# A change to a kernel

A Trainium2 kernel in raw Bass. Each change is traced through the code before it is run; then its result is given, and at the end why.

## The inputs

From the reference program:

~~~python
kernel_name = 'mk_xattn_ffn_d1_seqx_r8_e438d3'
~~~

The reference program's inputs, by name, type and shape:

~~~text
x: float32 [64, 64, 128]
ctx_1024: float32 [64, 64, 128]
mask_BxS2_ff1: float32 [64, 64]
L0_xattn_Wq: float32 [128, 128]
L0_xattn_bq: float32 [128]
L0_xattn_Wk: float32 [128, 128]
L0_xattn_bk: float32 [128]
L0_xattn_Wv: float32 [128, 128]
L0_xattn_bv: float32 [128]
L0_xattn_Wo: float32 [128, 128]
L0_xattn_bo: float32 [128]
L0_ffn_gate_w: float32 [128, 8]
L0_ffn_c_fc: float32 [8, 128, 512]
L0_ffn_fc_bias: float32 [8, 1, 512]
L0_ffn_c_proj: float32 [8, 512, 128]
L0_ffn_proj_bias: float32 [8, 1, 128]
~~~

## The kernel

This version passes the check below. Parts that the changes do not touch are left out, as marked.

~~~python
from contextlib import ExitStack
import concourse.bass as bass
import numpy as np
from concourse import mybir
F32 = mybir.dt.float32
F32R = mybir.dt.float32r
BF16 = mybir.dt.bfloat16
I32 = mybir.dt.int32
U32 = mybir.dt.uint32
ALU = mybir.AluOpType
ACT = mybir.ActivationFunctionType
AX = mybir.AxisListType
P = 128
TG = 4
NOWHERE = 1.0e6
EPS = 1e-5
def wait_before(engine, sem, value, met):
    if not isinstance(value, int):
        value = engine.compute_val(value)
    engine.wait_ge(met, 1)
    engine.wait_ge(sem, value)
def wait_later(engine, sem, value):
    if not isinstance(value, int) or value > 0:
        engine.wait_ge(sem, value)
class Chain:
    def __init__(self, engine, sem, per, turn):
        self.engine, self.sem, self.per, self.base, self.k = engine, sem, per, turn * per, 0
    def step(self, instruction):
        self.k += 1
        instruction.then_inc(self.sem, 1)
        self.engine.wait_ge(self.sem, self.base + self.k)
    def mark(self, instruction):
        self.k += 1
        instruction.then_inc(self.sem, 1)
    def end(self):
        assert self.k == self.per, (self.k, self.per)
def xattn_moe(nc, x, ctx_in, mask, wq, bq, wk, bk, wv, bv, wo, bo, gate_w, c_fc, fc_bias, c_proj, proj_bias, out):
    B, S, D = x.shape
    E, _, HID = c_fc.shape
    N = B * S
    H, DH = 16, D // 16
    PAIRS = H // 2
    GROUPS = N // (TG * P)
    TILES = N // P
    BG = TG * P // S
    TOK = TG * P
    CAP = int(1.25 * N * 2 / E)
    J = CAP // P
    HC = HID // P
    LINE = 2 * N
    ROW = D + 3
    SCALE = float(np.float32(1.0) / np.sqrt(np.float32(DH)))
    LOOPS = (GROUPS - 2) // 2
# ... lines 54 to 57 left out
    lines = nc.dram_tensor("lines", [E * LINE, ROW], F32, kind="Internal").ap()
    lines_fill = lines.rearrange("(e l) r -> e l r", e=E)[:, N:N + CAP, :].rearrange("e (p j) r -> p e (j r)", p=P)
    out_rows = out.rearrange("b s d -> (b s) d")
    with ExitStack() as stack:
        def sb(name, shape, dt=F32):
            return stack.enter_context(nc.sbuf_tensor(name, shape, dt))
        def sem(name):
            return stack.enter_context(nc.semaphore(name))
        bank = [stack.enter_context(nc.psum_tensor(f"bank{i}", [P, 512], F32)) for i in range(8)]
        score_bank, pt_bank, r_bank, o_bank, misc_a, misc_b = bank[0:2], bank[2], bank[3], bank[4:6], bank[6], bank[7]
# ... lines 68 to 70 left out
        before = sb("before", [P, P], BF16)
# ... lines 72 to 102 left out
        xT = sb("xT", [P, TOK])
        cT = sb("cT", [P, TOK])
# ... lines 105 to 110 left out
        total = sb("total", [P, 4, PAIRS])
        recip = sb("recip", [P, 4, PAIRS])
        half_rows = sb("half_rows", [P, 2, DH])
        recip_rows = [sb(f"recip_rows{i}", [P, PAIRS, 2, DH]) for i in range(2)]
        pT = [sb(f"pT{i}", [P, 512]) for i in range(2)]
        rT = sb("rT", [P, 512])
        o_mul = sb("o_mul", [P, 4, 2, S])
        oT = [sb(f"oT{i}", [P, TOK]) for i in range(2)]
        row = [sb(f"row{i}", [P, TG, ROW]) for i in range(2)]
        rows_at = [sb(f"rows_at{i}", [P, TG, 2], I32) for i in range(2)]
        stats2 = sb("stats2", [P, TG, 6])
        aggr2 = sb("aggr2", [P, TG, 2])
        rstd2 = sb("rstd2", [P, 4, TG])
        x2T = sb("x2T", [P, TOK])
        logits = sb("logits", [P, TG, E])
# ... lines 126 to 130 left out
        place = sb("place", [P, TG, 2, E])
# ... lines 132 to 147 left out
        fill = xs[0]
        names = """w_loaded small_loaded x_loaded0 x_loaded ctx_loaded0 ctx_loaded1 k_placed0 k_placed1 mask_placed stats_done ones_made
            consts_made fill_made filled setup v_bias_done out_bias_done heads_made inverted ln1_step rstd1_half rstd1_done rstd2_half centred
            xn_done xT_done cT_done k_done q_done v_done attn_done x2T_done logits_done ranks_done bias_done ffn_loaded keys_cleared0 keys_cleared1 values_cleared
            xT_copied cT_copied k_copied q_copied v_copied x2T_copied biased
            scores_done top_done shifted exp_done sum_step recip_done probsT_done probsT_copied
            heads_done recipT_copied o_step res_done ln2_step rstd2_done row_done
            route_step chosen_done gap_exp place_step scattered0 scattered1
            window_step start_done xs_loaded0 xs_loaded1 fc_loaded0 fc_loaded1 pj_loaded0 pj_loaded1
            xsT_done xsT_step xsT_split fc_step fc_split up_done gelu_done down_done slot_step y_done y_step y_scattered0 y_scattered1
            stored""".split()
        s = {n: sem(n) for n in names}
        x_loaded0, ln1_step = s["x_loaded0"], s["ln1_step"]
        ctx_loaded, k_placed = [s["ctx_loaded0"], s["ctx_loaded1"]], [s["k_placed0"], s["k_placed1"]]
        scattered, xs_loaded = [s["scattered0"], s["scattered1"]], [s["xs_loaded0"], s["xs_loaded1"]]
        fc_loaded, pj_loaded = [s["fc_loaded0"], s["fc_loaded1"]], [s["pj_loaded0"], s["pj_loaded1"]]
        y_scattered = [s["y_scattered0"], s["y_scattered1"]]
        AHEAD = 2
        LN1_STEPS, LN2_STEPS, ROUTE_STEPS, PLACE_STEPS, WINDOW_STEPS, SLOT_STEPS = 7, 8, 11, 7, 6, 6
        MIDDLE = dict(logits=0, choose=1, exp_gap=2, cT=0, xT=1, k=1, q=2, join1=2, attn=3, v=4, residual=5, ranks=5,
                      place=6, join0=6, normalise2=6, x2T=7)
        LAST = dict(logits=0, choose=1, exp_gap=2, ranks=1, place=2, join1=1, attn=2, residual=4, normalise2=5, x2T=5,
                    join0=6, logits1=6, choose1=7, ranks1=7)
        def groups(engine, body):
            body(0, 0, 0, True, False)
            body(1, 0, 1, False, False)
            with engine.Fori(1, GROUPS // 2 - 1) as i:
                body(2 * i, i, 0, False, False)
                body(2 * i + 1, i, 1, False, False)
            body(GROUPS - 2, GROUPS // 2 - 1, 0, False, False)
            body(GROUPS - 1, GROUPS // 2 - 1, 1, False, True)
        def experts(engine, body):
            body(0, 0, 0, False)
            body(1, 0, 1, False)
            with engine.Fori(1, E // 2 - 1) as i:
                body(2 * i, i, 0, False)
                body(2 * i + 1, i, 1, False)
            body(E - 2, E // 2 - 1, 0, False)
            body(E - 1, E // 2 - 1, 1, True)
        block = stack.enter_context(nc.Block())
        @block.sync
        def _(sp):
            def load_ctx(g, par):
                sp.dma_start(ctx_s[par][:, :, :], ctx_v[:, bass.ds(g * TG, TG), :]).then_inc(ctx_loaded[par], 16)
            def store_residual(g):
                wait_before(sp, s["res_done"], g + 1, s["consts_made"])
                sp.dma_start(out_v[:, bass.ds(g * TG, TG), :], res[:, bass.ds(g * TG, TG), :]).then_inc(s["stored"], 16)
            def place_keys(g, par):
                wait_before(sp, s["k_copied"], g + 1, s["consts_made"])
                for pair in range(PAIRS):
                    r = slice(2 * DH * pair, 2 * DH * (pair + 1))
                    sp.dma_start(k_blk[par][r, pair, :], kT[r, :]).then_inc(k_placed[par], 16)
# ... lines 200 to 205 left out
            sp.dma_start(fc_b[:, :], fc_bias).then_inc(s["ffn_loaded"], 16)
            sp.dma_start(pj_b[:, :, :], proj_bias.rearrange("e a d -> a e d").to_broadcast([P, E, D])).then_inc(s["ffn_loaded"], 16)
            sp.wait_ge(s["setup"], 4)
            sp.wait_ge(s["consts_made"], 1)
# ... lines 210 to 212 left out
            place_keys(0, 0)
            def body(g, half, par, first, last):
                if not (last or first):
                    wait_before(sp, s["cT_done"], g, s["consts_made"])
                    load_ctx(g + 1, 1 - par)
                if not last:
                    if not first:
                        wait_before(sp, s["scores_done"], BG * g, s["consts_made"])
                    place_keys(g + 1, 1 - par)
                if not first:
                    store_residual(g - 1)
            groups(sp, body)
            store_residual(GROUPS - 1)
            def load_weights(e, par):
                sp.dma_start(fc_s[par][:, :], c_fc.rearrange("e d h -> d e h")[:, bass.ds(e, 1), :].rearrange("d e h -> d (e h)")
                             ).then_inc(fc_loaded[par], 16)
                sp.dma_start(pj_s[par][:, :, :], c_proj.rearrange("e (c p) d -> p e c d", p=P)[:, bass.ds(e, 1), :, :]
                             .rearrange("p e c d -> p (e c) d")).then_inc(pj_loaded[par], 16)
            def window_start(e):
                return sp.value_load(start_i[0:1, bass.ds(e, 1)], min_val=0, max_val=E * LINE - CAP)
            def load_window(par, start):
                sp.dma_start(xs[par][:, :, :].rearrange("p j r -> p (j r)"),
                             lines[bass.ds(start, CAP), :].rearrange("(p j) r -> p (j r)", p=P)).then_inc(xs_loaded[par], 16)
# ... lines 236 to 253 left out
        def _(pool):
# ... lines 255 to 265 left out
            def rstd(variance, half, out_, n, gate, done):
                pool.tensor_tensor(half, variance, eps_t[:, 0:n], ALU.add).then_inc(s["rstd1_half"], 1)
                pool.wait_ge(s["rstd1_half"], gate)
                pool.tensor_tensor(out_, half, half_t[:, 0:n], ALU.pow).then_inc(done, 1)
            def normalise1(g, par, loop=True):
                wait_later(pool, s["xT_done"], g - 1)
                x_g = res[:, bass.ds(g * TG, TG), :]
                m, q = (a[:, bass.ds(g * TG, TG)].rearrange("p (t b) -> p t b", b=1).to_broadcast([P, TG, D]) for a in (mean1, rstd1))
                pool.tensor_tensor(xn[par][:, :, :], x_g, m, ALU.subtract).then_inc(s["centred"], 1)
                pool.wait_ge(s["centred"], g)
                pool.tensor_tensor(xn[par][:, :, :], xn[par][:, :, :], q, ALU.mult).then_inc(s["xn_done"], 1)
            def bias_residual(g, read=False):
                if not read:
                    wait_before(pool, s["centred"], g, s["consts_made"])
                r = res[:, bass.ds(g * TG, TG), :]
                pool.tensor_tensor(r, r, out_bias[:, :].rearrange("p (a d) -> p a d", a=1).to_broadcast([P, TG, D]), ALU.add).then_inc(s["biased"], 1)
            pool.wait_ge(ln1_step, LN1_STEPS)
            rstd(ln[:, 1, 0:TG], ln[:, 2, 0:TG], ln[:, 3, 0:TG], TG, 1, s["rstd1_done"])
# ... lines 284 to 302 left out
            for e in range(E):
                pool.dma_start(lines_fill[:, e, :], fill[:, :, :].rearrange("p j r -> p (j r)")).then_inc(s["filled"], 16)
            def route(g, half, par, tiles=range(TG)):
                wait_before(pool, s["place_step"], PLACE_STEPS * (g + 1), s["consts_made"])
                for t in tiles:
                    for k in range(2):
                        pool.indirect_dma_start(
                            lines, bass.IndirectOffsetOnAxis(ap=rows_at[par][:, t, k:k + 1], axis=0), row[par][:, t, :], None,
                            bounds_check=E * LINE - 1, oob_is_err=False).then_inc(scattered[par], 16)
            def power2(g):
                pool.wait_ge(s["ln2_step"], LN2_STEPS * (g + 1))
                wait_later(pool, s["row_done"], g)
                pool.tensor_tensor(rstd2[:, 2, :], aggr2[:, :, 0], minus_t[:, :], ALU.mult)
                rstd(aggr2[:, :, 1], rstd2[:, 0, :], rstd2[:, 1, :], TG, g + 3, s["rstd2_half"])
                pool.wait_ge(s["rstd2_half"], g + 1)
                pool.tensor_tensor(rstd2[:, 3, :], rstd2[:, 1, :], rstd2[:, 2, :], ALU.mult).then_inc(s["rstd2_done"], 1)
            pool.wait_ge(s["out_bias_done"], 2)
            pool.wait_ge(s["xn_done"], 1)
            bias_residual(0, True)
            bias_residual(1)
            def body(g, half, par, first, last):
                if not (isinstance(g, int) and g + 2 >= GROUPS):
                    normalise1(g + 2, par)
                    bias_residual(g + 2)
                if isinstance(g, int) and g == 1:
                    pool.wait_ge(s["filled"], 16 * E)
                if last:
                    route(g - 2, half - 1, par)
                if not first:
                    power2(g - 1)
                if not (last or isinstance(g, int) and g < 2):
                    route(g - 2, half - 1, par)
            groups(pool, body)
            route(GROUPS - 2, 0, 0, range(0, TG // 2))
            power2(GROUPS - 1)
            route(GROUPS - 2, 0, 0, range(TG // 2, TG))
            route(GROUPS - 1, 0, 1)
            def scatter(e, half, par, last):
                pool.wait_ge(s["slot_step"], SLOT_STEPS * (e + 1))
                wait_later(pool, y_scattered[1 - par], 16 * J * (half + par))
                for j in range(J):
                    if j % 4 == 0:
                        wait_before(pool, s["y_done"], 3 * e + j // 4 + 1, s["consts_made"])
                    pool.indirect_dma_start(
                        out_rows, bass.IndirectOffsetOnAxis(ap=y_at[par][:, j:j + 1], axis=0), y_s[par][:, j, :], None,
                        bounds_check=N - 1, oob_is_err=False, compute_op=ALU.add).then_inc(y_scattered[par], 16)
            pool.wait_ge(s["stored"], 16 * GROUPS)
            experts(pool, scatter)
            for par in range(2):
                pool.wait_ge(y_scattered[par], 16 * J * E // 2)
        @block.scalar
        def _(act):
            for i, b_ in enumerate((bq, bk, bv)):
                act.dma_start(cols[:, i:i + 1], b_.rearrange("(p a) -> p a", a=1)).then_inc(s["small_loaded"], 16)
            act.dma_start(mask_in[:, :], mask).then_inc(s["small_loaded"], 16)
            act.dma_start(bo_b[:, :], bo.rearrange("(a d) -> a d", a=1).to_broadcast([P, D])).then_inc(s["small_loaded"], 16)
            act.dma_start(gate_s[:, :], gate_w).then_inc(s["small_loaded"], 16)
            def copy(dst, src, done, **bias):
                act.activation(dst, src, ACT.Identity, **bias).then_inc(done, 1)
            def copy_cT(g):
                act.wait_ge(s["cT_done"], g + 1)
                wait_later(act, s["v_done"], g)
                copy(cT[:, :], misc_a[:, :], s["cT_copied"])
            def copy_xT(g):
                act.wait_ge(s["xT_done"], g + 1)
                wait_later(act, s["q_done"], g)
                copy(xT[:, :], misc_b[:, :], s["xT_copied"])
            def copy_k(g, half, par):
                act.wait_ge(s["k_done"], g + 1)
                wait_later(act, k_placed[1 - par], 16 * PAIRS * (half if par == 0 else half + 1))
                copy(kT[:, :], misc_a[:, :], s["k_copied"], bias=cols[:, 1:2])
            def copy_q(g, par):
                act.wait_ge(s["q_done"], g + 1)
                for h2 in range(2):
                    copy(q_blk[par][:, :, h2, :], misc_a[:, :].rearrange("p (b q) -> p b q", b=BG), s["q_copied"],
                         bias=q_bias[:, h2:h2 + 1], scale=q_scale[:, h2:h2 + 1])
            def copy_v(g, par):
                act.wait_ge(s["v_done"], g + 1)
                for pp in range(2):
                    r = slice(S * pp, S * (pp + 1))
                    copy(v_blk[par][r, :, :, pp, :].rearrange("k b j c -> k (b j) c"),
                         misc_a[r, :].rearrange("k (a c) -> k a c", c=2 * DH), s["v_copied"])
            def exp(n, k):
                act.wait_ge(s["shifted"], n + 1)
                act.activation(probs[k % 4][:, :, :], probs[k % 4][:, :, :], ACT.Exp).then_inc(s["exp_done"], 1)
            def copy_probsT(n, b, first):
                act.wait_ge(s["probsT_done"], n + 1)
                if not (first and b < 2):
                    act.wait_ge(s["heads_done"], n - 1)
                copy(pT[b % 2][:, :], pt_bank[:, :], s["probsT_copied"])
            def copy_recipT(quad, first):
                act.wait_ge(s["heads_done"], 4 * (quad + 1))
                if not first:
                    act.wait_ge(s["o_step"], 2 * quad)
                copy(rT[:, :], r_bank[:, :], s["recipT_copied"])
            def copy_x2T(g):
                act.wait_ge(s["x2T_done"], g + 1)
                wait_later(act, s["logits_done"], g)
                copy(x2T[:, :], misc_a[:, :], s["x2T_copied"])
            def normalise2(g, half, par):
                act.wait_ge(s["rstd2_done"], g + 1)
                wait_later(act, scattered[par], 16 * 2 * TG * half)
                for t in range(TG):
                    last = act.activation(row[par][:, t, 0:D], res[:, bass.ds(g * TG + t, 1), :].rearrange("p a d -> p (a d)"),
                                          ACT.Identity, bias=rstd2[:, 3, t:t + 1], scale=rstd2[:, 1, t:t + 1])
                last.then_inc(s["row_done"], 1)
            def exp_gap(g):
                act.wait_ge(s["chosen_done"], g + 1)
                act.activation(gap[:, 1, :], gap[:, 0, :], ACT.Exp).then_inc(s["gap_exp"], 1)
# ... lines 412 to 419 left out
            for n in range(AHEAD):
                exp(n, n)
            def body(g, half, par, first, last):
                for b in range(BG):
                    n = BG * g + b
                    at = LAST if last else MIDDLE
                    copy_probsT(n, b, first)
                    if b == 1 and not first:
                        copy_recipT(2 * g - 1, False)
                    if b == 5:
                        copy_recipT(2 * g, first)
                    if b == at["exp_gap"] and not (isinstance(g, int) and g < 2):
                        exp_gap(g - 2)
                    if not (last and b >= BG - AHEAD):
                        exp(n + AHEAD, b + AHEAD)
                    if not last:
                        if b == at["cT"]:
                            copy_cT(g + 1)
                        if b == at["xT"]:
                            copy_xT(g + 1)
                        if b == at["k"]:
                            copy_k(g + 1, half if par == 0 else half + 1, 1 - par)
                        if b == at["q"]:
                            copy_q(g + 1, 1 - par)
                        if b == at["v"]:
                            copy_v(g + 1, 1 - par)
                    if not first:
                        if b == at["normalise2"]:
                            normalise2(g - 1, half if par == 1 else half - 1, 1 - par)
                        if b == at["x2T"]:
                            copy_x2T(g - 1)
# ... lines 451 to 457 left out
            def gelus(e, half, par, last):
                act.wait_ge(s["bias_done"], e + 1)
                for c in range(HC):
                    for i, (a, b) in enumerate(((0, 512), (512, 1024), (1024, CAP))):
                        act.wait_ge(s["up_done"], 3 * HC * e + 3 * c + i + 1)
                        act.activation(hT[:, c, a:b], bank[(3 * c + i) % 4][:, 0:b - a], ACT.Gelu,
                                       bias=fc_e[par][:, c:c + 1]).then_inc(s["gelu_done"], 1)
            experts(act, gelus)
        @block.vector
        def _(dve):
            v = nc.vector
            v.memset(mask_rows[:, :, :], 0.0).then_inc(s["setup"], 1)
            def ln1(t0, t1, turn):
                ch = Chain(dve, ln1_step, LN1_STEPS, turn)
                m, var, tmp = ln[:, 0, t0:t1], ln[:, 1, t0:t1], ln[:, 2, t0:t1]
                st = stats[:, t0:t1, :]
                ch.step(v.tensor_tensor(m, st[:, :, 1], st[:, :, 4], ALU.add))
                ch.step(v.tensor_scalar(m, m, 0.5, None, ALU.mult))
                ch.step(v.tensor_tensor(tmp, st[:, :, 1], m, ALU.subtract))
                ch.step(v.tensor_tensor(tmp, tmp, tmp, ALU.mult))
                ch.step(v.tensor_tensor(var, st[:, :, 2], st[:, :, 5], ALU.add))
                ch.step(v.tensor_scalar(var, var, 1.0 / D, None, ALU.mult))
                ch.step(v.tensor_tensor(var, var, tmp, ALU.add))
                ch.end()
# ... lines 482 to 494 left out
            dve.wait_ge(s["out_bias_done"], 1)
            v.tensor_scalar(q_scale[:, :], q_scale[:, :], SCALE, None, ALU.mult).then_inc(s["setup"], 1)
            dve.wait_ge(s["setup"], 2)
            dve.wait_ge(s["small_loaded"], 16 * 6)
            v.tensor_scalar(q_bias[:, :], q_scale[:, :], cols[:, 0:1], None, ALU.mult).then_inc(s["setup"], 1)
            mch = Chain(dve, s["window_step"], 6, 0)
            mch.step(v.tensor_scalar(mask_f[:, 0, :], mask_in[:, :], -1.0, 1.0, ALU.mult, ALU.add))
# ... lines 502 to 509 left out
            v.memset(three_ones[0:3, :], 1.0).then_inc(s["ones_made"], 1)
            v.memset(half_rows[:, :, :], 0.0).then_inc(s["heads_made"], 1)
            dve.wait_ge(s["heads_made"], 1)
            for h2 in range(2):
                v.memset(half_rows[S * h2:S * (h2 + 1), h2, :], 1.0).then_inc(s["heads_made"], 1)
            dve.wait_ge(s["heads_made"], 3)
            dve.wait_ge(s["x_loaded"], 16)
# ... lines 517 to 520 left out
            dve.wait_ge(s["attn_done"], 1)
            v.tensor_tensor(out_bias[:, :], misc_b[:, 0:D], bo_b[:, :], ALU.add).then_inc(s["out_bias_done"], 1)
            def top_of(n, k):
                dve.wait_ge(s["scores_done"], n + 1)
                sc = score_bank[k % 2][:, :].rearrange("p (a k) -> p a k", k=S)
                v.reduce_max(top[:, k % 4, :], sc, AX.X).then_inc(s["top_done"], 1)
            def shift(n, k):
                sc = score_bank[k % 2][:, :].rearrange("p (a k) -> p a k", k=S)
                wait_later(dve, s["probsT_done"], n - 3)
                dve.wait_ge(s["top_done"], n + 1)
                v.tensor_tensor(probs[k % 4][:, :, :], sc,
                                top[:, k % 4, :].rearrange("p (a b) -> p a b", b=1).to_broadcast([P, PAIRS, S]),
                                ALU.subtract).then_inc(s["shifted"], 1)
            def sums(n, k):
                dve.wait_ge(s["exp_done"], n + 1)
                v.reduce_sum(total[:, k % 4, :], probs[k % 4][:, :, :], AX.X).then_inc(s["sum_step"], 1)
            def invert(n, k):
                dve.wait_ge(s["sum_step"], n + 1)
                v.reciprocal(recip[:, k % 4, :], total[:, k % 4, :]).then_inc(s["inverted"], 1)
            def spread(n, k):
                wait_later(dve, s["heads_done"], n - 1)
                dve.wait_ge(s["inverted"], n + 1)
                v.tensor_tensor(recip_rows[k % 2][:, :, :, :].rearrange("p a h c -> p a (h c)"),
                                recip[:, k % 4, :].rearrange("p (a b) -> p a b", b=1).to_broadcast([P, PAIRS, 2 * DH]),
                                half_rows[:, :, :].rearrange("p (b h) c -> p b (h c)", b=1).to_broadcast([P, PAIRS, 2 * DH]),
                                ALU.mult).then_inc(s["recip_done"], 1)
            def join_heads(quad, par, q2):
                dve.wait_ge(s["recipT_copied"], quad + 1)
                v.tensor_tensor(o_mul[:, :, :, :].rearrange("p b h q -> p (b h q)"), o_bank[q2][:, :], rT[:, :], ALU.mult).then_inc(s["o_step"], 1)
                dve.wait_ge(s["o_step"], 2 * quad + 1)
                v.tensor_tensor(oT[par][:, q2 * 256:(q2 + 1) * 256].rearrange("p (b q) -> p b q", b=4),
                                o_mul[:, :, 0, :], o_mul[:, :, 1, :], ALU.add).then_inc(s["o_step"], 1)
            def residual(g):
                dve.wait_ge(s["attn_done"], g + 2)
                dve.wait_ge(s["biased"], g + 1)
                r = res[:, bass.ds(g * TG, TG), :]
                v.tensor_tensor(r, misc_b[:, :].rearrange("p (t d) -> p t d", t=TG), r, ALU.add).then_inc(s["res_done"], 1)
                wait_before(dve, s["res_done"], g + 1, s["setup"])
                ch = Chain(dve, s["ln2_step"], LN2_STEPS, g)
                for t in range(TG):
                    ch.mark(v.bn_stats(stats2[:, t, :], res[:, bass.ds(g * TG + t, 1), :].rearrange("p a d -> p (a d)")))
                wait_before(dve, s["ln2_step"], ch.base + TG, s["setup"])
                for t in range(TG):
                    ch.mark(v.bn_aggr(aggr2[:, t, :], stats2[:, t, :]))
                ch.end()
            def choose(g):
                dve.wait_ge(s["logits_done"], g + 1)
                ch = Chain(dve, s["route_step"], ROUTE_STEPS, g)
                ch.mark(v.tensor_copy(logits[:, :, :].rearrange("p t e -> p (t e)"), misc_b[:, 0:TG * E]))
                wait_before(dve, s["route_step"], ch.base + 1, s["setup"])
                for t in range(TG):
                    ch.mark(v.max(best[:, t, :], logits[:, t, :]))
                wait_before(dve, s["route_step"], ch.base + 1 + TG, s["setup"])
                for t in range(TG):
                    ch.mark(v.max_index(best_at[:, t, :], best[:, t, :], logits[:, t, :]))
                dve.wait_ge(s["route_step"], ch.base + 1 + 2 * TG)
                wait_later(dve, s["ranks_done"], g)
                ch.step(v.tensor_tensor(chosen[:, :, :, :],
                                        best_at[:, :, 0:2].rearrange("p t (k a) -> p t k a", a=1).to_broadcast([P, TG, 2, E]),
                                        iota8[:, :].rearrange("p (a b e) -> p a b e", a=1, b=1).to_broadcast([P, TG, 2, E]), ALU.is_equal))
                v.tensor_tensor(gap[:, 0, :], best[:, :, 1], best[:, :, 0], ALU.subtract).then_inc(s["chosen_done"], 1)
                ch.mark(v.tensor_tensor(signed[:, :, :, :].rearrange("p t k e -> p t (k e)"), chosen[:, :, :, :].rearrange("p t k e -> p t (k e)"),
                                        sign[:, :, :].rearrange("p k e -> p (k e)").rearrange("p (a c) -> p a c", a=1).to_broadcast([P, TG, 2 * E]), ALU.mult))
                ch.end()
            def place_rows(g, half, par):
                dve.wait_ge(s["ranks_done"], g + 1)
                ch = Chain(dve, s["place_step"], PLACE_STEPS, g)
                nr = next_row[:, :, :].rearrange("p k e -> p (k e)")
                ch.step(v.tensor_tensor(place[:, :, :, :].rearrange("p t k e -> p t (k e)"),
                                        misc_b[:, 0:TG * 2 * E].rearrange("p (t c) -> p t c", t=TG),
                                        nr.rearrange("p (a c) -> p a c", a=1).to_broadcast([P, TG, 2 * E]), ALU.add))
                ch.step(v.tensor_tensor(place[:, :, :, :], place[:, :, :, :], chosen[:, :, :, :], ALU.mult))
                ch.step(v.reduce_sum(place_f[:, :, :], place[:, :, :, :], AX.X))
                v.tensor_copy(rows_at[par][:, :, :], place_f[:, :, :])
                ch.mark(v.tensor_tensor(nr, misc_b[:, TG * 2 * E:(TG + 1) * 2 * E], nr, ALU.add))
                dve.wait_ge(s["gap_exp"], g + 1)
                ch.step(v.tensor_scalar(gap[:, 2, :], gap[:, 1, :], 1.0, None, ALU.add))
                ch.step(v.reciprocal(row[par][:, :, D], gap[:, 2, :]))
                v.tensor_copy(row[par][:, :, D + 2], number[:, bass.ds(g * TG, TG)])
                ch.mark(v.tensor_tensor(row[par][:, :, D + 1], row[par][:, :, D], gap[:, 1, :], ALU.mult))
                ch.end()
# ... lines 602 to 604 left out
            def body(g, half, par, first, last):
                for b in range(BG):
                    n = BG * g + b
                    at = LAST if last else MIDDLE
                    more = not (last and b >= BG - AHEAD)
                    late = not (isinstance(g, int) and g < 2)
                    if more:
                        top_of(n + AHEAD, b + AHEAD)
                    if not (first and b == 0):
                        spread(n - 1, b + BG - 1)
                    if b == at["residual"] and not first:
                        residual(g - 1)
                    sums(n, b)
                    if more:
                        shift(n + AHEAD, b + AHEAD)
                    invert(n, b)
                    if b == at["choose"] and late:
                        choose(g - 2)
                    if b == at["place"] and late:
                        place_rows(g - 2, half - 1, par)
                    if b == at["join1"] and not first:
                        join_heads(2 * g - 1, 1 - par, 1)
                    if b == at["join0"]:
                        join_heads(2 * g, par, 0)
                    if last and b == at["choose1"]:
                        choose(g - 1)
            groups(dve, body)
            spread(BG * GROUPS - 1, BG - 1)
            place_rows(GROUPS - 2, 0, 0)
            join_heads(2 * GROUPS - 1, 1, 1)
            residual(GROUPS - 1)
            choose(GROUPS - 1)
            place_rows(GROUPS - 1, 0, 1)
            wch = Chain(dve, s["window_step"], WINDOW_STEPS, 1)
            wch.step(v.tensor_scalar(first_f[:, :], middle[:, :], -float(CAP), None, ALU.add))
            wch.step(v.tensor_scalar(n_all[:, :], next_row[:, 0, :], 1.0, None, ALU.add))
# ... lines 641 to 646 left out
            def split_weights(e, half, par):
                high, low = (part[:, :] for part in fc_r[par])
                dve.wait_ge(fc_loaded[par], 16 * (half + 1))
                v.tensor_copy(high, fc_s[par][:, :]).then_inc(s["fc_step"], 1)
                v.tensor_copy(fc_e[par][:, :], fc_b[:, bass.ds(e * HC, HC)]).then_inc(s["bias_done"], 1)
                dve.wait_ge(s["fc_step"], e + 1)
                v.tensor_tensor(low, fc_s[par][:, :], high, ALU.subtract).then_inc(s["fc_split"], 1)
            def split_tokens(e, par, i):
                a, b = 512 * i, min(512 * (i + 1), CAP)
                high, low = (part[:, a:b] for part in xsT[par])
                dve.wait_ge(s["xsT_done"], 3 * e + i + 1)
                wait_later(dve, s["up_done"], 3 * HC * (e - 1))
                v.tensor_copy(high, bank[4 + i % 2][:, 0:b - a]).then_inc(s["xsT_step"], 1)
                dve.wait_ge(s["xsT_step"], 3 * e + i + 1)
                v.tensor_tensor(low, bank[4 + i % 2][:, 0:b - a], high, ALU.subtract).then_inc(s["xsT_split"], 1)
            def weigh(e, par, i):
                j0, j1 = 4 * i, min(4 * i + 4, J)
                n = j1 - j0
                dve.wait_ge(s["down_done"], J * e + j1)
                v.tensor_tensor(y_s[par][:, j0:j1, :], bank[6 + i % 2][:, 0:n * D].rearrange("p (j d) -> p j d", j=n),
                                pj_b[:, bass.ds(e, 1), :].to_broadcast([P, n, D]), ALU.add).then_inc(s["y_step"], 1)
                dve.wait_ge(s["y_step"], 3 * e + i + 1)
                v.tensor_tensor(y_s[par][:, j0:j1, :], y_s[par][:, j0:j1, :],
                                slot_w[par][:, j0:j1].rearrange("p (j a) -> p j a", a=1).to_broadcast([P, n, D]), ALU.mult).then_inc(s["y_done"], 1)
            def weigh_slots(e, half, par):
                wait_later(dve, y_scattered[par], 16 * J * half)
# ... lines 673 to 684 left out
            def expert(e, half, par, last):
                weigh_slots(e, half, par)
                if not last:
                    nh = half if par == 0 else half + 1
                    split_weights(e + 1, nh, 1 - par)
                    split_tokens(e + 1, 1 - par, 0)
                    split_tokens(e + 1, 1 - par, 1)
                weigh(e, par, 0)
                if not last:
                    split_tokens(e + 1, 1 - par, 2)
                weigh(e, par, 1)
                weigh(e, par, 2)
# ... lines 697 to 702 left out
        def _(pe):
            mm = nc.tensor.matmul
            def transposed(dst, src, done):
                for t in range(TG):
                    last = nc.tensor.transpose(dst[:, t * P:(t + 1) * P], src[:, t, 0:D], ident[:, :])
                last.then_inc(done, 1)
            def task_cT(g, par, ctx_count):
                pe.wait_ge(ctx_loaded[par], 16 * ctx_count)
                transposed(misc_a, ctx_s[par], s["cT_done"])
            def task_xT(g, par):
                pe.wait_ge(s["xn_done"], g + 1)
                transposed(misc_b, xn[par], s["xT_done"])
            def task_k(g):
                pe.wait_ge(s["cT_copied"], g + 1)
                mm(misc_a[:, :], wk_s, cT[:, :], start=True, stop=True).then_inc(s["k_done"], 1)
            def task_q(g):
                pe.wait_ge(s["xT_copied"], g + 1)
                pe.wait_ge(s["k_copied"], g + 1)
                mm(misc_a[:, :], wq_s, xT[:, :], start=True, stop=True).then_inc(s["q_done"], 1)
            def task_v(g):
                pe.wait_ge(s["q_copied"], 2 * (g + 1))
                w = wv_s.rearrange("p (j a c) -> p j a c", a=2, c=2 * DH)
                for b in range(BG):
                    for pp in range(2):
                        last = mm(misc_a[S * pp:S * (pp + 1), b * S:(b + 1) * S].rearrange("k (j c) -> k j c", j=TG),
                                  cT[:, b * S:(b + 1) * S], w[:, :, pp, :], start=True, stop=True)
                last.then_inc(s["v_done"], 1)
            def task_attn(g, par):
                pe.wait_ge(s["o_step"], 4 * (g + 1))
                for t in range(TG):
                    last = mm(misc_b[:, t * D:(t + 1) * D], oT[par][:, t * P:(t + 1) * P], wo_s, start=True, stop=True)
                last.then_inc(s["attn_done"], 1)
            def task_x2T(g, par):
                pe.wait_ge(s["row_done"], g + 1)
                transposed(misc_a, row[par], s["x2T_done"])
            def task_logits(g):
                pe.wait_ge(s["x2T_copied"], g + 1)
                pe.wait_ge(s["res_done"], g + 1)
                for t in range(TG):
                    for h in range(2):
                        last = mm(misc_b[S * h:S * (h + 1), t * E:(t + 1) * E], x2T[:, t * P + S * h:t * P + S * (h + 1)], gate_s[:, :],
                                  start=True, stop=True)
                last.then_inc(s["logits_done"], 1)
            def task_ranks(g):
                pe.wait_ge(s["route_step"], ROUTE_STEPS * (g + 1))
                c = 2 * E
                sg = signed[:, :, :, :].rearrange("p t k e -> p (t k e)")
                mm(misc_b[:, 0:TG * c], before[:, :], sg, start=True, stop=False, skip_group_check=True)
                for d in range(1, TG):
                    mm(misc_b[:, d * c:TG * c], all_ones[:, :], sg[:, 0:(TG - d) * c], start=False, stop=False, skip_group_check=True)
                for t in range(TG):
                    last = mm(misc_b[:, TG * c:(TG + 1) * c], all_ones[:, :], sg[:, t * c:(t + 1) * c],
                              start=False, stop=t == TG - 1, skip_group_check=True)
                last.then_inc(s["ranks_done"], 1)
            def scores(n, b, par):
                wait_later(pe, s["shifted"], n - 1)
                m = mask_rows[:, bass.ds(n, 1), :].to_broadcast([P, PAIRS, S])
                bank_ = score_bank[b % 2][:, :].rearrange("p (a k) -> p a k", k=S)
                mm(bank_, three_ones[:, :], m, start=True, stop=False)
                mm(bank_, q_blk[par][:, b, :, :].rearrange("p h q -> p (h q)"), k_blk[par][:, :, b * S:(b + 1) * S],
                   start=False, stop=True).then_inc(s["scores_done"], 1)
            def group_placed(half, par):
                pe.wait_ge(s["q_copied"], 2 * (2 * half + par + 1))
                pe.wait_ge(k_placed[par], 16 * PAIRS * (half + 1))
            def transpose_probs(n, b, first):
                pe.wait_ge(s["exp_done"], n + 1)
                if not (first and b == 0):
                    pe.wait_ge(s["probsT_copied"], n)
                for j in range(4):
                    last = nc.tensor.transpose(pt_bank[:, j * P:(j + 1) * P],
                                               probs[b % 4][:, 2 * j:2 * j + 2, :].rearrange("p a k -> p (a k)"), ident[:, :])
                last.then_inc(s["probsT_done"], 1)
            def heads(n, b, par, quad):
                pe.wait_ge(s["probsT_copied"], n + 1)
                q, into = b % 4, o_bank[b // 4]
                if q == 0:
                    wait_later(pe, s["o_step"], 2 * (quad - 1))
                    wait_later(pe, s["recipT_copied"], quad)
                for j in range(4):
                    mm(into[32 * j:32 * (j + 1), q * P:(q + 1) * P], v_blk[par][:, b, j, :, :].rearrange("k a c -> k (a c)"),
                       pT[b % 2][:, j * P:(j + 1) * P], start=True, stop=True)
                pe.wait_ge(s["recip_done"], n + 1)
                nc.tensor.transpose(r_bank[:, q * P:(q + 1) * P], recip_rows[b % 2][:, :, :, :].rearrange("p a h c -> p (a h c)"),
                                    ident[:, :]).then_inc(s["heads_done"], 1)
            pe.wait_ge(s["consts_made"], 5)
            task_xT(0, 0)
# ... lines 789 to 793 left out
            pe.wait_ge(s["small_loaded"], 16 * 6)
            mm(misc_b[:, 0:D], cols[:, 2:3].to_broadcast([P, P]), wo_s, start=True, stop=True).then_inc(s["attn_done"], 1)
            pe.wait_ge(s["v_copied"], 2)
            pe.wait_ge(s["ones_made"], 2)
# ... lines 798 to 801 left out
            def body(g, half, par, first, last):
                nh, np_ = (half, 1) if par == 0 else (half + 1, 0)
                for b in range(BG):
                    n = BG * g + b
                    if b < BG - AHEAD - 1:
                        scores(n + AHEAD + 1, b + AHEAD + 1, par)
                    elif not last:
                        if b == BG - AHEAD - 1:
                            group_placed(nh, np_)
                        scores(n + AHEAD + 1, b + AHEAD + 1 - BG, np_)
                    transpose_probs(n, b, first)
                    if b == 0:
                        if not first:
                            heads(n - 1, BG - 1, 1 - par, None)
                    else:
                        heads(n - 1, b - 1, par, 2 * g + (b - 1) // 4)
                    at = LAST if last else MIDDLE
                    late = not (isinstance(g, int) and g < 2)
                    if b == at["logits"] and late:
                        wait_later(pe, s["place_step"], PLACE_STEPS * (g - 2))
                        task_logits(g - 2)
                    if not last:
                        if b == at["cT"]:
                            wait_later(pe, s["x2T_copied"], g - 1)
                            task_cT(g + 1, 1 - par, nh + 1)
                        if b == at["xT"]:
                            if first:
                                pe.wait_ge(s["out_bias_done"], 2)
                            wait_later(pe, s["route_step"], ROUTE_STEPS * (g - 1))
                            task_xT(g + 1, 1 - par)
                        if b == at["k"]:
                            task_k(g + 1)
                        if b == at["q"]:
                            task_q(g + 1)
                        if b == at["v"]:
                            task_v(g + 1)
                    if last and b == at["ranks"]:
                        task_ranks(g - 2)
                    if b == at["attn"] and not first:
                        if last:
                            pe.wait_ge(s["place_step"], PLACE_STEPS * (g - 1))
                        else:
                            pe.wait_ge(s["xT_copied"], g + 2)
                        task_attn(g - 1, 1 - par)
                    if not last and b == at["ranks"] and late:
                        pe.wait_ge(s["res_done"], g)
                        task_ranks(g - 2)
                    if b == at["x2T"] and not first:
                        pe.wait_ge(s["v_copied"], 2 * (g + 1) if last else 2 * (g + 2))
                        task_x2T(g - 1, 1 - par)
                    if last and b == at["logits1"]:
                        task_logits(g - 1)
                    if last and b == at["ranks1"]:
                        task_ranks(g - 1)
            groups(pe, body)
            heads(BG * GROUPS - 1, BG - 1, 1, None)
            g = GROUPS - 1
            pe.wait_ge(s["place_step"], PLACE_STEPS * g)
            task_attn(g, 1)
            task_x2T(g, 1)
            pe.wait_ge(s["res_done"], g + 1)
            task_logits(g)
            task_ranks(g)
            def slots_T(e, half, par, i):
                pe.wait_ge(xs_loaded[par], 16 * (half + 1))
                wait_later(pe, s["xsT_split"], 3 * e + (1 if i == 2 else 0))
                for j in range(4 * i, min(4 * i + 4, J)):
                    last = nc.tensor.transpose(bank[4 + i % 2][:, (j - 4 * i) * P:(j - 4 * i + 1) * P], xs[par][:, j, 0:D], ident[:, :])
                last.then_inc(s["xsT_done"], 1)
# ... lines 871 to 894 left out
            def expert(e, half, par, last):
                nh = half if par == 0 else half + 1
                up(e, par)
                if not last:
                    slots_T(e + 1, nh, 1 - par, 0)
                    slots_T(e + 1, nh, 1 - par, 1)
                pe.wait_ge(pj_loaded[par], 16 * (half + 1))
                down(e, par, range(0, 4))
                if not last:
                    slots_T(e + 1, nh, 1 - par, 2)
                down(e, par, range(4, J))
# ... lines 906 to 908 left out
_INS = ["x", "ctx_1024", "mask_BxS2_ff1", "L0_xattn_Wq", "L0_xattn_bq", "L0_xattn_Wk", "L0_xattn_bk", "L0_xattn_Wv",
        "L0_xattn_bv", "L0_xattn_Wo", "L0_xattn_bo", "L0_ffn_gate_w", "L0_ffn_c_fc", "L0_ffn_fc_bias",
        "L0_ffn_c_proj", "L0_ffn_proj_bias"]
def kernel(**inputs):
# ... lines 913 to 916 left out
    for name in _INS:
# ... lines 918 to 922 left out
        args.append(nc.dram_tensor(f"in_{name}", a.shape, mybir.dt.from_np(a.dtype), kind="ExternalInput").ap())
    shape = inputs["x"].shape
    args.append(nc.dram_tensor("out_x", shape, F32, kind="ExternalOutput").ap())
# ... lines 926 to 929 left out
~~~

## The check

Each version is built for the chip and then run in the instruction-level simulator with its race detector on. The run must end, and the outputs must be finite and agree with the reference within bounds. A version can fail by a data race, a semaphore race, a deadlock, NaN or inf, wrong values, a read of memory that it has not written, or a refusal by the build. The simulator fills memory that was never written with NaN and refuses most reads of bytes that still belong to an earlier tile.

## Change 1, to the kernel above

~~~diff
--- before.py
+++ after.py
@@ -114,7 +114,7 @@
         recip_rows = [sb(f"recip_rows{i}", [P, PAIRS, 2, DH]) for i in range(2)]
         pT = [sb(f"pT{i}", [P, 512]) for i in range(2)]
         rT = sb("rT", [P, 512])
-        o_mul = sb("o_mul", [P, 4, 2, S])
+        o_mul = [sb(f"o_mul{i}", [P, 4, 2, S]) for i in range(2)]
         oT = [sb(f"oT{i}", [P, TOK]) for i in range(2)]
         row = [sb(f"row{i}", [P, TG, ROW]) for i in range(2)]
         rows_at = [sb(f"rows_at{i}", [P, TG, 2], I32) for i in range(2)]
@@ -151,7 +151,7 @@
             xn_done xT_done cT_done k_done q_done v_done attn_done x2T_done logits_done ranks_done bias_done ffn_loaded keys_cleared0 keys_cleared1 values_cleared
             xT_copied cT_copied k_copied q_copied v_copied x2T_copied biased
             scores_done top_done shifted exp_done sum_step recip_done probsT_done probsT_copied
-            heads_done recipT_copied o_step res_done ln2_step rstd2_done row_done
+            heads_done recipT_copied o_scaled o_joined res_done ln2_step rstd2_done row_done
             route_step chosen_done gap_exp place_step scattered0 scattered1
             window_step start_done xs_loaded0 xs_loaded1 fc_loaded0 fc_loaded1 pj_loaded0 pj_loaded1
             xsT_done xsT_step xsT_split fc_step fc_split up_done gelu_done down_done slot_step y_done y_step y_scattered0 y_scattered1
@@ -320,20 +320,42 @@
             pool.wait_ge(s["xn_done"], 1)
             bias_residual(0, True)
             bias_residual(1)
+            def spread(n, k):
+                wait_later(pool, s["heads_done"], n - 1)
+                pool.wait_ge(s["inverted"], n + 1)
+                pool.tensor_tensor(recip_rows[k % 2][:, :, :, :].rearrange("p a h c -> p a (h c)"),
+                                   recip[:, k % 4, :].rearrange("p (a b) -> p a b", b=1).to_broadcast([P, PAIRS, 2 * DH]),
+                                   half_rows[:, :, :].rearrange("p (b h) c -> p b (h c)", b=1).to_broadcast([P, PAIRS, 2 * DH]),
+                                   ALU.mult).then_inc(s["recip_done"], 1)
+            def join_heads(quad, par, q2):
+                pool.wait_ge(s["o_scaled"], quad + 1)
+                pool.tensor_tensor(oT[par][:, q2 * 256:(q2 + 1) * 256].rearrange("p (b q) -> p b q", b=4),
+                                   o_mul[q2][:, :, 0, :], o_mul[q2][:, :, 1, :], ALU.add).then_inc(s["o_joined"], 1)
             def body(g, half, par, first, last):
-                if not (isinstance(g, int) and g + 2 >= GROUPS):
-                    normalise1(g + 2, par)
-                    bias_residual(g + 2)
-                if isinstance(g, int) and g == 1:
-                    pool.wait_ge(s["filled"], 16 * E)
-                if last:
-                    route(g - 2, half - 1, par)
-                if not first:
-                    power2(g - 1)
-                if not (last or isinstance(g, int) and g < 2):
-                    route(g - 2, half - 1, par)
+                at = LAST if last else MIDDLE
+                for b in range(BG):
+                    n = BG * g + b
+                    if isinstance(g, int) and g == 2 and b == 0:
+                        pool.wait_ge(s["filled"], 16 * E)
+                    if b < TG and not (isinstance(g, int) and g < 3):
+                        route(g - 3, half - 2 if par == 0 else half - 1, 1 - par, (b,))
+                    if last and b >= TG:
+                        route(g - 2, half - 1, par, (b - TG,))
+                    spread(n, b)
+                    if b == at["join1"] and not first:
+                        join_heads(2 * g - 1, 1 - par, 1)
+                    if b == at["join0"]:
+                        join_heads(2 * g, par, 0)
+                    if not (isinstance(g, int) and g + 2 >= GROUPS):
+                        if b == 4:
+                            normalise1(g + 2, par)
+                        if b == 5:
+                            bias_residual(g + 2)
+                    if b == at["residual"] and not first:
+                        power2(g - 1)
             groups(pool, body)
             route(GROUPS - 2, 0, 0, range(0, TG // 2))
+            join_heads(2 * GROUPS - 1, 1, 1)
             power2(GROUPS - 1)
             route(GROUPS - 2, 0, 0, range(TG // 2, TG))
             route(GROUPS - 1, 0, 1)
@@ -393,7 +415,7 @@
             def copy_recipT(quad, first):
                 act.wait_ge(s["heads_done"], 4 * (quad + 1))
                 if not first:
-                    act.wait_ge(s["o_step"], 2 * quad)
+                    act.wait_ge(s["o_scaled"], quad)
                 copy(rT[:, :], r_bank[:, :], s["recipT_copied"])
             def copy_x2T(g):
                 act.wait_ge(s["x2T_done"], g + 1)
@@ -537,19 +559,10 @@
             def invert(n, k):
                 dve.wait_ge(s["sum_step"], n + 1)
                 v.reciprocal(recip[:, k % 4, :], total[:, k % 4, :]).then_inc(s["inverted"], 1)
-            def spread(n, k):
-                wait_later(dve, s["heads_done"], n - 1)
-                dve.wait_ge(s["inverted"], n + 1)
-                v.tensor_tensor(recip_rows[k % 2][:, :, :, :].rearrange("p a h c -> p a (h c)"),
-                                recip[:, k % 4, :].rearrange("p (a b) -> p a b", b=1).to_broadcast([P, PAIRS, 2 * DH]),
-                                half_rows[:, :, :].rearrange("p (b h) c -> p b (h c)", b=1).to_broadcast([P, PAIRS, 2 * DH]),
-                                ALU.mult).then_inc(s["recip_done"], 1)
-            def join_heads(quad, par, q2):
+            def scale_heads(quad, q2):
                 dve.wait_ge(s["recipT_copied"], quad + 1)
-                v.tensor_tensor(o_mul[:, :, :, :].rearrange("p b h q -> p (b h q)"), o_bank[q2][:, :], rT[:, :], ALU.mult).then_inc(s["o_step"], 1)
-                dve.wait_ge(s["o_step"], 2 * quad + 1)
-                v.tensor_tensor(oT[par][:, q2 * 256:(q2 + 1) * 256].rearrange("p (b q) -> p b q", b=4),
-                                o_mul[:, :, 0, :], o_mul[:, :, 1, :], ALU.add).then_inc(s["o_step"], 1)
+                wait_later(dve, s["o_joined"], quad - 1)
+                v.tensor_tensor(o_mul[q2][:, :, :, :].rearrange("p b h q -> p (b h q)"), o_bank[q2][:, :], rT[:, :], ALU.mult).then_inc(s["o_scaled"], 1)
             def residual(g):
                 dve.wait_ge(s["attn_done"], g + 2)
                 dve.wait_ge(s["biased"], g + 1)
@@ -610,8 +623,6 @@
                     late = not (isinstance(g, int) and g < 2)
                     if more:
                         top_of(n + AHEAD, b + AHEAD)
-                    if not (first and b == 0):
-                        spread(n - 1, b + BG - 1)
                     if b == at["residual"] and not first:
                         residual(g - 1)
                     sums(n, b)
@@ -623,15 +634,14 @@
                     if b == at["place"] and late:
                         place_rows(g - 2, half - 1, par)
                     if b == at["join1"] and not first:
-                        join_heads(2 * g - 1, 1 - par, 1)
+                        scale_heads(2 * g - 1, 1)
                     if b == at["join0"]:
-                        join_heads(2 * g, par, 0)
+                        scale_heads(2 * g, 0)
                     if last and b == at["choose1"]:
                         choose(g - 1)
             groups(dve, body)
-            spread(BG * GROUPS - 1, BG - 1)
             place_rows(GROUPS - 2, 0, 0)
-            join_heads(2 * GROUPS - 1, 1, 1)
+            scale_heads(2 * GROUPS - 1, 1)
             residual(GROUPS - 1)
             choose(GROUPS - 1)
             place_rows(GROUPS - 1, 0, 1)
@@ -728,7 +738,7 @@
                                   cT[:, b * S:(b + 1) * S], w[:, :, pp, :], start=True, stop=True)
                 last.then_inc(s["v_done"], 1)
             def task_attn(g, par):
-                pe.wait_ge(s["o_step"], 4 * (g + 1))
+                pe.wait_ge(s["o_joined"], 2 * (g + 1))
                 for t in range(TG):
                     last = mm(misc_b[:, t * D:(t + 1) * D], oT[par][:, t * P:(t + 1) * P], wo_s, start=True, stop=True)
                 last.then_inc(s["attn_done"], 1)
@@ -776,7 +786,7 @@
                 pe.wait_ge(s["probsT_copied"], n + 1)
                 q, into = b % 4, o_bank[b // 4]
                 if q == 0:
-                    wait_later(pe, s["o_step"], 2 * (quad - 1))
+                    wait_later(pe, s["o_scaled"], quad - 1)
                     wait_later(pe, s["recipT_copied"], quad)
                 for j in range(4):
                     mm(into[32 * j:32 * (j + 1), q * P:(q + 1) * P], v_blk[par][:, b, j, :, :].rearrange("k a c -> k (a c)"),
~~~

### Trace

1. The diff, hunk by hunk.
 - `o_mul` becomes two SBUF buffers of `[P, 4, 2, S]`.
 - Semaphore `o_step` is replaced by `o_scaled` and `o_joined`.
 - Pool gains `spread` (reads `recip`, `half_rows`; writes `recip_rows`) and `join_heads` (reads `o_mul[q2]`, writes `oT`). Its group body becomes a loop over `b`. The `filled` wait moves from `g == 1` to `g == 2`, and `route` moves to `g - 3`, one tile per `b`.
 - The Pool tail gains `join_heads(2 * GROUPS - 1, 1, 1)`.
 - ACT `copy_recipT` waits on `o_scaled`.
 - DVE loses `spread`; `join_heads` shrinks to `scale_heads`.
 - PE waits in `task_attn` and `heads` change semaphore and count.

2. Sizes. `v.max` over `E` logits and the name `iota8`, which is broadcast to width `E`, point to E = 8. The pieces `(0, 512), (512, 1024), (1024, CAP)` need CAP in 1025..1536. With CAP = 0.3125 N, N lies in 3277..4915. `GROUPS` = N/512 must be even for `groups`, so N = 4096, `GROUPS` = 8, CAP = 1280 and J = 10. S is 64 and BG is 8. The extra `o_mul` costs 4*2*64*4 = 2048 bytes per partition; the total cannot be formed from the printed lines.

3. Are the new operands legal on Pool? `spread` and the half-sum read and write SBUF only: `recip`, `half_rows`, `recip_rows`, `o_mul`, `oT`. The product that reads PSUM `o_bank` stays on DVE. The Trainium skill's PSUM page says GpSimd cannot touch PSUM, and no moved operand does.

4. `o_mul`, `rT` and `o_bank`. For quad 2: `copy_recipT(2)` waits `o_scaled` >= 2, so quads 0 and 1 have read `rT`. `scale_heads(2, 0)` waits `recipT_copied` >= 3 and `o_joined` >= 1, so join 0 has released `o_mul[0]`. `heads` at q = 0 for quad 2 waits `o_scaled` >= 1, so `o_bank[0]` has been read. Quads 0 and 1 yield skipped `o_joined` waits of -1 and 0. The last quad, 15, waits `o_joined` >= 14, which covers join 13. The counts fit one increment per quad.

5. The removed DVE `spread` took away program order between its read of `recip` and `invert`. Can `invert(n)` overwrite `recip[:, n % 4]` before Pool's `spread(n - 4)` reads it? `exp(n)` on ACT follows `copy_probsT(n - 2)`, which waits `heads_done` >= n - 3. That means `heads(n - 4)` completed, and it waits `recip_done` >= n - 3. For n = 4, `copy_probsT(2)` has b = 2, so its wait of 1 is present. `recip` is ordered.

6. `oT[par]`: `join_heads(2 * g, par, 0)` overwrites what `task_attn(g - 2)` read. Pool ran `power2(g - 2)` in body g - 1 at b = 5. It waits `ln2_step` from `residual(g - 2)`, which waits `attn_done` >= g. For g = 2, `power2(0)` in body 1 does this. Closed by `pool.wait_ge(s["ln2_step"], LN2_STEPS * (g + 1))`.

7. Is there a cycle? In a middle body, PE `task_attn(g - 1)` at b = 3 needs join 2g - 1 on Pool at b = 2, behind `spread(8g + 2)`. That spread needs `inverted` from DVE at b = 2 and `heads(8g)` from PE at b = 1. `scale_heads(2g - 1, 1)` needs `copy_recipT(2g - 1)` at b = 1, fed by `heads(8g - 1)` at b = 0. All lie earlier. At the tail, Pool's `route(6)` needs `place_rows(6)`, which DVE issues before `scale_heads(15, 1)`, and its `ranks_done` comes from PE at b = 7. No cycle in the printed lines; ACT lines 451 to 457 are left out.

8. Now the `route` guard: `if b < TG and not (isinstance(g, int) and g < 3)`. Which g are integers? `groups` calls `body(0, ...)` and `body(1, ...)`, then `with engine.Fori(1, GROUPS // 2 - 1) as i: body(2 * i, i, 0, ...)`, then 6 and 7. The loop runs i = 1, 2, so groups 2 to 5 come from a runtime expression. `wait_before` handles exactly that case with `if not isinstance(value, int): value = engine.compute_val(value)`. In the loop `isinstance(g, int)` is false, so the guard admits every trip. The first trip has g = 2 and calls `route(-1, ..., 1, (b,))` for b = 0..3. The old guards, `g < 2` and `g == 1`, cut only at Python integers.

9. What does `route(-1)` do? Its wait is `PLACE_STEPS * (g + 1)` = 11 * 0 = 0, met at once. It issues two indirect DMAs per tile, 8 in all, from `row[1]` at indices `rows_at[1]`, adding 128 to `scattered[1]`. The first writer of `rows_at[1]` is `place_rows(1, ..., 1)` in body 3. The first printed writer of `row[1]` columns 0:D is ACT `normalise2(1)` at b = 6 of body 2. Pool issues the b = 0 pair before `spread(16)`, so the indices read are unwritten bytes. What those bytes do as an index under `oob_is_err=False` is not settled by the text.

10. Does anything order ACT behind these source reads? `normalise2(1)` in body 2 has half - 1 = 0, so `wait_later(act, scattered[par], 16 * 2 * TG * half)` evaluates to 0. It overwrites `row[1]` while the eight DMAs may be in flight. Later, `normalise2(3)` wants `scattered[1]` >= 128. The spurious 128 already meets it, so ACT may overwrite `row[1]` while the genuine `route(1)` is still reading it.

11. The `filled` wait: `if isinstance(g, int) and g == 2 and b == 0`. With `GROUPS` = 8 the integers are 0, 1, 6 and 7, so the wait is never emitted. The fill writes `lines_fill`, rows N to N + CAP of each expert, with `.then_inc(s["filled"], 16)`. The scatters have all of `lines` as their destination operand, and `rows_at` picks the rows. The removed `g == 1` wait was the printed order between them. The DMA page of the Trainium skill says two DMAs through the same engine or queue are not ordered, and only the completion semaphore orders them. At the first scatter in body 2, fill and scatter writes to `lines` are unordered. Pool lines 284 to 302 are left out, but the fill loop follows them, so no wait there can cover it.

12. The rest of the route schedule is sound for real g: body 3 routes group 0, body 6 group 3. Body 7 routes 4 at b < 4 and 5 at b = 4..7; the tail routes 6 and 7. Only the -1 trip is extra.

13. Ranking. The first damaged instruction is the scatter at g = 2, b = 0. It writes `lines` with no order after the fill, and its reads of `row[1]` are unordered with `normalise2(1)`. Both orders are absent on every schedule. The same instruction also takes unwritten indices, so an unwritten-memory report is the nearest rival; the early `scattered[1]` counts come later. The forecast is a failure, most likely reported as a data race.

Verdict before the run: it fails with a data race (chance of passing: 4 in 100).

### Result

The version read memory that it had not written, or went out of bounds.

~~~text
RuntimeError: Attempt to read data for sbuf tensor rows_at1 (id: 71) accessed memory that's uninitialized
~~~

## Trying a fix

Steps 8 and 9 found this: `rows_at1` is `rows_at[1]`, read by `route(-1)` on the trip with g = 2. Step 11's missing `filled` wait shares the cause. Peeling groups 2 and 3 makes both `isinstance` guards see integers, keeping one tile per `b`.

~~~diff
--- before.py
+++ after.py
@@ -172,5 +172,7 @@
             body(0, 0, 0, True, False)
             body(1, 0, 1, False, False)
-            with engine.Fori(1, GROUPS // 2 - 1) as i:
+            body(2, 1, 0, False, False)
+            body(3, 1, 1, False, False)
+            with engine.Fori(2, GROUPS // 2 - 1) as i:
                 body(2 * i, i, 0, False, False)
                 body(2 * i + 1, i, 1, False, False)
~~~

Body 2 now skips the scatter and waits `filled` >= 128; body 3 starts with `route(0)`. Bodies 4 and 5 remain a loop of one trip, and every group still runs once on each engine, so the `scattered` counts return to 128 per group. New risks are a larger program, a one-trip loop, and a left-out line that treats integer groups differently. Printed orders of `recip`, `o_mul`, `oT` and `row` hold, so passing is likely. Chance of passing: 84 in 100.

The patched version passed the check.

The pass confirms that the unwritten read of `rows_at1` is gone. It does not test the restored `filled` wait alone, and the patched version was not run on a chip. The patch cures the fault and keeps every line of the change; it gives up one loop trip for a larger program on every engine. The guards on Pool could instead be kept to Python integers by routing group `g - 2` after the loop over `b`, excluding `g < 2`, with the `filled` wait back at `g == 1`; this was not tried.

## Why change 1 failed

The deciding rule is the check's: no read of memory never written. Before the change, `route(g - 2, half - 1, par)` was safe on the same loop trip, because `g` = 2 gives group 0 and the groups to be excluded, 0 and 1, are Python integers.

The second fault rests on the rule from the Trainium skill's DMA page that step 11 cites; before the change the `filled` wait stood at `g == 1`, which is an integer.

A chip could be harmed too (not run): whatever bytes `rows_at[1]` holds steer eight scatters, and their 128 on `scattered[1]` meets the wait of `normalise2(3)` early, so `row[1]` may be overwritten while `route(1)` reads it.

The trace in hindsight. Steps 8 and 9 reached the cause, including the unwritten `rows_at[1]`. Step 13 went wrong by ranking a race above what it called "an unwritten-memory report". An indirect DMA has no destination until `rows_at[par][:, t, k:k + 1]` is read, and `normalise2(1)` comes only at b = 6, so the unwritten index is met first. Step 9 left the matter at "not settled by the text", though the check itself names such a read as a failure, whatever value the bytes hold. Step 9 also misread `PLACE_STEPS` as 11, which is `ROUTE_STEPS`; it is 7, and the product is 0 either way. Step 2's range for N is slightly off: with `int`, CAP in 1025..1536 gives N from 3280 to 4918, and N = 4096 still follows.

Step 11's second fault is real by the printed code, but the failing run stopped without reporting it. The patched version does not have it: group 2 is now a Python integer, so the `filled` wait is emitted before the first `route`. Nor does it have the spurious trip behind step 10. The counts in step 4 and the orders in steps 5 and 6 hold.

To carry over. When a change delays work by one more group, check that every group which a guard excludes, or singles out for a wait, is a Python integer there, since `isinstance(g, int)` is false where `g` is a runtime expression, as on the trips of the loop in change 1. If an indirect DMA then runs early, ask first whether its index buffer has been written.
